# A change to a kernel

A Trainium2 kernel in raw Bass. Each change is traced through the code before it is run; then its result is given, and at the end why.

## The inputs

From the reference program:

~~~python
kernel_name = 'mk_seq_preln_d1_jaxref_r4_7a21b0'
_drawn_inputs = setup_inputs
def setup_inputs(seed: int=0):
    np.random.seed(seed)
    _w = jnp.asarray
    def _L0_attn_setup():
        import jax, jax.numpy as jnp
        import numpy as np
        N_EMBD = 256
        N_HEAD = 16
        HEAD = N_EMBD // N_HEAD
        key = jax.random.key(seed)
        ks = jax.random.split(key, 6)
        B, S = (4, 512)
        scale = 1.0 / np.sqrt(N_EMBD)
        return {'x': jax.random.normal(ks[0], (B, S, N_EMBD), dtype=jnp.float32), 'Wq': jax.random.normal(ks[1], (N_EMBD, N_EMBD), dtype=jnp.float32) * scale, 'Wk': jax.random.normal(ks[2], (N_EMBD, N_EMBD), dtype=jnp.float32) * scale, 'Wv': jax.random.normal(ks[3], (N_EMBD, N_EMBD), dtype=jnp.float32) * scale, 'Wo': jax.random.normal(ks[4], (N_EMBD, N_EMBD), dtype=jnp.float32) * scale, 'bo': jnp.zeros((N_EMBD,), dtype=jnp.float32)}
    _L0_attn_in = _L0_attn_setup()
    def _L0_ffn_setup():
        import jax, jax.numpy as jnp
        import numpy as np
        INT8_MAX = 127.0
        def _absmax_scale(x, axes):
            amax = jnp.max(jnp.abs(x), axis=axes, keepdims=True)
            return jnp.maximum(amax, 1e-12) / INT8_MAX
        key = jax.random.key(seed)
        k1, k2 = jax.random.split(key)
        lhs = jax.random.normal(k1, (4, 2048, 256), dtype=jnp.float32)
        rhs = jax.random.normal(k2, (256, 256), dtype=jnp.float32)
        return {'lhs': lhs, 'rhs': rhs}
    _L0_ffn_in = _L0_ffn_setup()
    _d = {'L0_attn_x': _L0_attn_in['x'], 'L0_attn_Wq': _L0_attn_in['Wq'], 'L0_attn_Wk': _L0_attn_in['Wk'], 'L0_attn_Wv': _L0_attn_in['Wv'], 'L0_attn_Wo': _L0_attn_in['Wo'], 'L0_attn_bo': _L0_attn_in['bo'], 'L0_ffn_rhs': _L0_ffn_in['rhs']}
    _x0 = _d['L0_attn_x']
    _d['L0_attn_x'] = jax.random.normal(jax.random.fold_in(jax.random.key(seed), 1), (4, 2048, 256), dtype=_x0.dtype)
    del _x0
    return _d
def setup_inputs(seed=0):
    import zlib
    import numpy as np
    out = dict(_drawn_inputs(seed))
    spreads = {'L0_attn_bo': (0.0, 0.1)}
    factors = {}
    for name, (base, spread) in spreads.items():
        noise = np.random.default_rng([zlib.crc32(name.encode()), seed]).standard_normal(out[name].shape)
        drawn = base * np.exp(spread * noise) if base else spread * noise
        out[name] = jnp.asarray(drawn.astype(out[name].dtype))
    for name, factor in factors.items():
        out[name] = (out[name] * factor).astype(out[name].dtype)
    return out
~~~

## The kernel

This version passes the check below. Parts that the changes do not touch are left out, as marked.

~~~python
import concourse.bass as bass
from concourse import mybir
from contextlib import ExitStack
F32 = mybir.dt.float32
BF16 = mybir.dt.bfloat16
ALU = mybir.AluOpType
ACT = mybir.ActivationFunctionType
AX = mybir.AxisListType
B, S, D = 4, 2048, 256
H, DH = 16, 16
P = 128
TOK = B * S
CH = 512
NCH = S // CH
TPC = CH // P
KC = D // P
G = 4
NG = H // G
ITS = B * NG
NT = S // P
PARTS = 3
TERMS = [(0, 0), (0, 1), (1, 0), (1, 1), (0, 2), (2, 0)]
ROWS = DH * len(TERMS)
STACK = ROWS + PARTS
NEG = -3.0e38
EPS = 1e-5
MAGIC = 12582912.0
SCALE = float(DH) ** -0.5
def chunk_pairs():
    return [(a, k) for k in reversed(range(NCH)) for a in reversed(range(k, NCH))]
MAX_ITEMS = [(h, a * TPC + t, k) for a, k in chunk_pairs() for t in range(TPC) for h in range(G)]
STEPS = [(c, kb) for c in reversed(range(NCH)) for kb in range(TPC * (c + 1))]
NMAX = len(MAX_ITEMS) + 2
NSTEP = len(STEPS)
LAG = 2
PRING = 4
def step_cols(c, kb):
    return max(0, kb - TPC * c) * P
def over_batches(eng, body):
    with eng.Fori(0, B - 1) as b:
        body(b, False)
    body(B - 1, True)
def hold(eng, sem, value, passed):
    eng.wait_ge(sem, value)
    eng.sem_inc(passed, 1)
def build(nc, x, Wq, Wk, Wv, Wo, bo, Wf, out):
    x_t = x.rearrange("b s d -> (b s) d")
    out_t = out.rearrange("b s d -> (b s) d")
    def dram(name, shape, dt):
        return nc.dram_tensor(name, shape, dt, kind="Internal").ap()
    qk_d = [dram("q_parts", (PARTS, B * D, S), BF16), dram("k_parts", (PARTS, B * D, S), BF16)]
    v_d = dram("v_ones", (ITS, P, NT, G * 32), F32)
    u_d = dram("unnormalised", (ITS * G, 32, S), F32)
    r_d = dram("inverse_sums", (ITS * G, S), F32)
    with ExitStack() as ctx:
        passed = {e: ctx.enter_context(nc.semaphore(f"passed_{e}")) for e in ("sp", "pool", "dve")}
        PS = ctx.enter_context(nc.psum_tensor("psum", [P, 8, 512], F32))
        identf = ctx.enter_context(nc.sbuf_tensor("identf", [P, P], F32))
        identb = ctx.enter_context(nc.sbuf_tensor("identb", [P, P], BF16))
        mask = ctx.enter_context(nc.sbuf_tensor("mask", [P, CH], F32))
        eps = ctx.enter_context(nc.sbuf_tensor("eps", [P, 1], F32))
        constants(nc, passed, identf, identb, mask, eps)
        project(nc, passed, x_t, Wq, Wk, Wv, qk_d, v_d, PS, identf, eps)
        attend(nc, passed, qk_d, v_d, u_d, r_d, PS, identb, mask)
        finish(nc, passed, x_t, Wo, bo, Wf, u_d, r_d, out_t, PS, identf, identb, eps)
def constants(nc, passed, identf, identb, mask, eps):
    with ExitStack() as ctx:
        set_ = ctx.enter_context(nc.semaphore("c_set"))
        done = ctx.enter_context(nc.semaphore("c_done"))
        block = ctx.enter_context(nc.Block())
        @block.gpsimd
        def _(pool):
            nc.gpsimd.memset(identf[:], 0.0).then_inc(set_, 1)
            nc.gpsimd.memset(identb[:], 0.0).then_inc(set_, 1)
            nc.gpsimd.memset(mask[:], 0.0).then_inc(set_, 1)
            nc.gpsimd.memset(eps[:], EPS).then_inc(done, 1)
            hold(pool, set_, 3, passed["pool"])
            for m in (identf, identb):
                nc.gpsimd.affine_select(out=m[:], in_=m[:], compare_op=ALU.not_equal, fill=1.0, base=0,
                                        pattern=[[-1, P]], channel_multiplier=1).then_inc(done, 1)
            nc.gpsimd.affine_select(out=mask[:, CH - P:], in_=mask[:, CH - P:], compare_op=ALU.is_ge, fill=NEG,
                                    base=0, pattern=[[-1, P]], channel_multiplier=1).then_inc(done, 1)
            hold(pool, done, 4, passed["pool"])
def project(nc, passed, x_t, Wq, Wk, Wv, qk_d, v_d, PS, identf, eps):
    ctx = ExitStack()
    with ctx:
        def sb(name, shape, dt=F32):
            return ctx.enter_context(nc.sbuf_tensor(name, shape, dt))
        def sem(name):
            return ctx.enter_context(nc.semaphore(name))
# ... lines 91 to 97 left out
        rstd = [sb(f"rstd{s}", [P, TPC]) for s in range(2)]
        part = [[sb(f"part{s}{i}", [P, 2, KC, CH], BF16) for i in range(PARTS)] for s in range(2)]
        rest = [sb(f"rest{s}", [P, 2, KC, CH]) for s in range(2)]
        vst = [sb(f"vst{s}", [P, TPC, H, 32]) for s in range(2)]
# ... lines 102 to 119 left out
        STORES = 2 * PARTS + NG
        block = ctx.enter_context(nc.Block())
        def ahead(b, c, k):
            return b + (c + k) // NCH, (c + k) % NCH
        @block.sync
        def _(sp):
            def load(b, c):
                sp.dma_start(xs[c % 2][:], x_t[bass.ds((b * NCH + c) * CH, CH), :]
                             .rearrange("(t p) d -> p t d", p=P)).then_inc(x_in[c % 2], 16)
            for s in range(2):
                sp.sem_inc(stored[s], 16)
            hold(sp, ones_set, 2, passed["sp"])
            load(0, 0)
            for t, src in zip(w, (Wq, Wk, Wv)):
                sp.dma_start(t[:], src.rearrange("(k p) n -> p k n", p=P)).then_inc(w_in, 16)
            load(0, 1)
            def batch(b, last):
                for c in range(NCH):
                    n, s = b * NCH + c, c % 2
                    if not (last and c + 2 >= NCH):
                        hold(sp, xn_ready, n + 1, passed["sp"])
                        load(*ahead(b, c, 2))
                    hold(sp, lo_ready, n * 2 + 2, passed["sp"])
                    for i in range(2):
                        for p in range(PARTS):
                            sp.dma_start(qk_d[i][p, bass.ds(b * D, D), c * CH:(c + 1) * CH]
                                         .rearrange("(o r) t -> r o t", r=P),
                                         part[s][p][:, i]).then_inc(stored[s], 16)
                    hold(sp, v_staged, n + 2, passed["sp"])
                    for g in range(NG):
                        sp.dma_start(v_d[bass.ds(b * NG + g, 1), :, c * TPC:(c + 1) * TPC, :]
                                     .rearrange("o p k d -> (o p) k d"),
                                     vst[s][:, :, g * G:(g + 1) * G, :].rearrange("p t h d -> p t (h d)")
                                     ).then_inc(stored[s], 16)
            over_batches(sp, batch)
            for s in range(2):
                hold(sp, stored[s], 16 + B * NCH // 2 * 16 * STORES, passed["sp"])
        @block.vector
        def _(dve):
            def layernorm(b, c):
                n, s = b * NCH + c, c % 2
                dve.wait_ge(tposed, n + 1)
                dve.wait_ge(x_in[s], (b * 2 + c // 2 + 1) * 16)
                for t in range(TPC):
                    i = nc.vector.bn_stats(stats[s][:, t, :], xs[s][:, t, :])
                i.then_inc(stats_done, 1)
                hold(dve, stats_done, n + 1, passed["dve"])
                for t in range(TPC):
                    i = nc.vector.bn_aggr(mv[s][:, t, :], stats[s][:, t, :])
                i.then_inc(var_ready, 1)
                dve.wait_ge(std_ready, n + 1)
                nc.vector.reciprocal(rstd[s][:], std[s][:]).then_inc(rstd_ready, 1)
                dve.wait_ge(rstd_ready, n + 1)
                for t in range(TPC):
                    i = nc.vector.tensor_scalar(xn[s][:, t, :], xs[s][:, t, :], mv[s][:, t, 0:1],
                                                rstd[s][:, t:t + 1], ALU.subtract, ALU.mult)
                i.then_inc(xn_ready, 1)
            def split(b, c):
                n, s = b * NCH + c, c % 2
                dve.wait_ge(stored[s], (b * 2 + c // 2) * (16 * STORES) + 16)
                for i in range(2):
                    dve.wait_ge(hi_ready, n * 2 + i + 1)
                    nc.vector.tensor_tensor(rest[s][:, i], PS[:, 2 + 2 * i:4 + 2 * i, :], part[s][0][:, i],
                                            ALU.subtract).then_inc(rest_ready, 1)
                for i in range(2):
                    dve.wait_ge(mid_ready, n * 2 + i + 1)
                    nc.vector.tensor_tensor(part[s][2][:, i], rest[s][:, i], part[s][1][:, i],
                                            ALU.subtract).then_inc(lo_ready, 1)
            for s in range(2):
                nc.vector.memset(vst[s][:, :, :, DH:32], 1.0).then_inc(ones_set, 1)
            dve.sem_inc(rest_ready, 2)
            layernorm(0, 0)
            def batch(b, last):
                for c in range(NCH):
                    if not (last and c + 1 >= NCH):
                        layernorm(*ahead(b, c, 1))
                    split(b, c)
            over_batches(dve, batch)
        @block.scalar
        def _(act):
            def root(b, c):
                n, s = b * NCH + c, c % 2
                act.wait_ge(var_ready, n + 1)
                nc.scalar.activation(std[s][:], mv[s][:, :, 1], ACT.Sqrt, bias=eps[:, 0:1]).then_inc(std_ready, 1)
            def take_xT(b, c):
                n, s = b * NCH + c, c % 2
                act.wait_ge(v_ready, n)
                act.wait_ge(tposed, n + 3)
                nc.scalar.copy(xnT[s][:], PS[:, 0:2, :]).then_inc(xT_ready, 1)
            act.sem_inc(v_staged, 1)
            root(0, 0)
            act.wait_ge(tposed, 3)
            nc.scalar.copy(xnT[0][:], PS[:, 0:2, :]).then_inc(xT_ready, 1)
            def batch(b, last):
                for c in range(NCH):
                    n, s = b * NCH + c, c % 2
                    more = not (last and c + 1 >= NCH)
                    if more:
                        root(*ahead(b, c, 1))
                    act.wait_ge(stored[s], (b * 2 + c // 2) * (16 * STORES) + 16)
                    for i in range(2):
                        act.wait_ge(qk_ready, n * 2 + i + 1)
                        nc.scalar.copy(part[s][0][:, i], PS[:, 2 + 2 * i:4 + 2 * i, :]).then_inc(hi_ready, 1)
                    if more:
                        take_xT(*ahead(b, c, 1))
                    for i in range(2):
                        act.wait_ge(rest_ready, n * 2 + i + 3)
                        nc.scalar.copy(part[s][1][:, i], rest[s][:, i]).then_inc(mid_ready, 1)
                    act.wait_ge(v_ready, n + 2)
                    nc.scalar.copy(vst[s][:, :, :, 0:DH],
                                   PS[:, 6:8, :].rearrange("p b (t h d) -> p (b t) h d", h=H, d=DH)
                                   ).then_inc(v_staged, 1)
            over_batches(act, batch)
        @block.tensor
        def _(pe):
            def transpose(b, c):
                n, s = b * NCH + c, c % 2
                pe.wait_ge(xn_ready, n + 1)
                for f in range(KC):
                    for t in range(TPC):
                        i = nc.tensor.transpose(PS[:, f, t * P:(t + 1) * P], xn[s][:, t, f * P:(f + 1) * P],
                                                identf[:])
                i.then_inc(tposed, 1)
            pe.sem_inc(tposed, 2)
            pe.sem_inc(v_ready, 1)
            transpose(0, 0)
            pe.wait_ge(w_in, 48)
            def batch(b, last):
                for c in range(NCH):
                    n, s = b * NCH + c, c % 2
                    pe.wait_ge(xT_ready, n + 1)
                    for i in range(2):
                        pe.wait_ge(rest_ready, n * 2 + i + 1)
                        for o in range(KC):
                            for k in range(KC):
                                m = nc.tensor.matmul(PS[:, 2 + 2 * i + o, :], w[i][:, k, o * P:(o + 1) * P],
                                                     xnT[s][:, k, :], start=k == 0, stop=k == KC - 1)
                        m.then_inc(qk_ready, 1)
                    if not (last and c + 1 >= NCH):
                        transpose(*ahead(b, c, 1))
                    pe.wait_ge(v_staged, n + 1)
                    for t in range(TPC):
                        for k in range(KC):
                            m = nc.tensor.matmul(PS[:, 6 + t // 2, (t % 2) * D:(t % 2 + 1) * D],
                                                 xnT[s][:, k, t * P:(t + 1) * P], w[2][:, k, :],
                                                 start=k == 0, stop=k == KC - 1)
                    m.then_inc(v_ready, 1)
            over_batches(pe, batch)
def attend(nc, passed, qk_d, v_d, u_d, r_d, PS, identb, mask):
    ctx = ExitStack()
    SN = G * S // P
    with ctx:
        def sb(name, shape, dt=F32):
            return ctx.enter_context(nc.sbuf_tensor(name, shape, dt))
        def sem(name):
            return ctx.enter_context(nc.semaphore(name))
        Q = [sb(f"Q{p}", [STACK, G, S], BF16) for p in range(2)]
        K = [sb(f"K{p}", [STACK, G, S], BF16) for p in range(2)]
        V = [sb(f"V{p}", [P, NT, G * 32]) for p in range(2)]
        prob = [sb(f"prob{s}", [P, G, CH]) for s in range(PRING)]
        ust = [sb(f"ust{s}", [P, CH]) for s in range(2)]
        junk = [sb(f"junk{s}", [P, CH], BF16) for s in range(3)]
        pmax = sb("pmax", [P, G, NT, NCH])
        negm = sb("negm", [P, 2, 2 * NT])
        negr = sb("negr", [P, 2, 2 * NT])
        mparts = sb("mparts", [P, 2, PARTS, 2 * NT], BF16)
        sums = sb("sums", [P, SN])
        inv = sb("inv", [P, SN])
        mT = sb("mT", [PARTS * 2 * NT, 2, P], BF16)
        chunk_in = [[sem(f"chunk_in{p}{c}") for c in range(NCH)] for p in range(2)]
        init = sem("init")
        mrows_in = sem("mrows_in")
        sums_in = sem("sums_in")
        inv_ready = sem("inv_ready")
        r_stored = sem("r_stored")
        s_ready = sem("s_ready")
        exp_done = sem("exp_done")
        masked = sem("masked")
        p_free = sem("p_free")
        u_ready = sem("u_ready")
        u_staged = sem("u_staged")
        u_stored = [sem(f"u_stored{s}") for s in range(2)]
        mx_ready = sem("mx_ready")
        mx_free = sem("mx_free")
        comb = sem("comb")
        mp_ready = sem("mp_ready")
        mT_ready = sem("mT_ready")
        LOADS = 2 * len(TERMS) + 1
        COMB = 4
        MROWS = 16 * 2 * PARTS
        block = ctx.enter_context(nc.Block())
        RING = 3
        SB, UB, MB = 0, RING, RING + 2
        NS = NSTEP * G
        def score_slot(p, i):
            return ((1 - p) * NS + i) % RING
        def last_user(p, i):
            n = (1 - p) * NS + i
            back = next(b for b in range(1, 2 * RING) if (n - b) % (2 * NS) % RING == score_slot(p, i))
            return i - back
        def iterations(eng, body, pairs=ITS // 2 - 1):
            body(0, 0)
            with eng.Fori(0, pairs) as j:
                body(j, 1)
                body(j + 1, 0)
            for it in range(2 * pairs + 1, ITS):
                body(it // 2, it % 2)
        def exists(j, p, k):
            return not isinstance(j, int) or 0 <= 2 * j + p + k < ITS
        def before(j, p):
            return (j, 0) if p == 1 else (j - 1, 1)
        def after(j, p):
            return (j, 1) if p == 0 else (j + 1, 0)
        @block.sync
        def _(sp):
            def load(j, p, c):
                it = j * 2 + p
                cols = slice(c * CH, (c + 1) * CH)
                for st, i in ((Q[p], 0), (K[p], 1)):
                    for t, term in enumerate(TERMS):
                        sp.dma_start(st[t * DH:(t + 1) * DH, :, cols],
                                     qk_d[i][term[i], bass.ds(it * (G * DH), G * DH), cols]
                                     .rearrange("(h d) t -> d h t", d=DH)).then_inc(chunk_in[p][c], 16)
                sp.dma_start(V[p][:, c * TPC:(c + 1) * TPC, :],
                             v_d[bass.ds(it, 1), :, c * TPC:(c + 1) * TPC, :]
                             .rearrange("o p k d -> (o p) k d")).then_inc(chunk_in[p][c], 16)
            def max_rows(j, p):
                it = j * 2 + p
                hold(sp, mT_ready, it + 1, passed["sp"])
                for a in range(2):
                    for i in range(PARTS):
                        sp.dma_start(Q[p][ROWS + i:ROWS + i + 1, 2 * a:2 * a + 2, :]
                                     .rearrange("p h (q n) -> p (h q) n", n=P),
                                     mT[i * 2 * NT:(i + 1) * 2 * NT, a, :]).then_inc(mrows_in, 16)
            def sums_to(it):
                hold(sp, r_stored, it * 16 + 16, passed["sp"])
                sp.dma_start(sums[:], u_d[bass.ds(it * G, G), DH, :].rearrange("h (a n) -> h a n", n=SN)
                             ).then_inc(sums_in, 16)
            def inverses_from(it):
                hold(sp, inv_ready, it + 1, passed["sp"])
                sp.dma_start(r_d[bass.ds(it * G, G), :].rearrange("h (a n) -> (h a) n", n=SN),
                             inv[:]).then_inc(r_stored, 16)
            sp.sem_inc(r_stored, 16)
            for s in range(2):
                sp.sem_inc(u_stored[s], 16)
            for p in range(2):
                for c in reversed(range(NCH)):
                    load(0, p, c)
            max_rows(0, 0)
            def body(j, p):
                it = j * 2 + p
                for ci, c in enumerate(reversed(range(NCH))):
                    hold(sp, u_staged, it * NCH + ci + 3, passed["sp"])
                    sp.dma_start(u_d[bass.ds(it * G, G), :, c * CH:(c + 1) * CH].rearrange("h r t -> (h r) t"),
                                 ust[ci % 2][:]).then_inc(u_stored[ci % 2], 16)
                    if exists(j, p, 2):
                        load(j + 1, p, c)
                    if ci == 0 and exists(j, p, -1):
                        for s in range(2):
                            hold(sp, u_stored[s], it * 32 + 16, passed["sp"])
                        sums_to(it - 1)
                    if ci == 1:
                        if exists(j, p, -1):
                            inverses_from(it - 1)
                        if exists(j, p, 1):
                            max_rows(*after(j, p))
            iterations(sp, body, ITS // 2 - 2)
            for s in range(2):
                hold(sp, u_stored[s], 16 + ITS * NCH // 2 * 16, passed["sp"])
            sums_to(ITS - 1)
            inverses_from(ITS - 1)
            hold(sp, r_stored, ITS * 16 + 16, passed["sp"])
        @block.tensor
        def _(pe):
            def max_tile(j, p, k):
                it = j * 2 + p
                pe.wait_ge(mx_free, it * NMAX + k + 1)
                bank = PS[:, MB + k % RING, :]
                if k >= len(MAX_ITEMS):
                    a = k - len(MAX_ITEMS)
                    if a == 0:
                        pe.wait_ge(mp_ready, it + 1)
                    nc.tensor.transpose(bank.bitcast(BF16)[0:PARTS * 2 * NT, 0:P],
                                        mparts[:, a].rearrange("p x q -> p (x q)"), identb[:]
                                        ).then_inc(mx_ready, 1)
                    return
                h, qt, kc = MAX_ITEMS[k]
                if k % (G * TPC) == 0:
                    for c in {qt // TPC, kc}:
                        pe.wait_ge(chunk_in[p][c], (j + 1) * (16 * LOADS))
                n = CH if kc < qt // TPC else (qt % TPC + 1) * P
                nc.tensor.matmul(bank[:, 0:n], Q[p][0:ROWS, h, qt * P:(qt + 1) * P],
                                 K[p][0:ROWS, h, kc * CH:kc * CH + n], start=True, stop=True
                                 ).then_inc(mx_ready, 1)
            def values(j, p, k):
                it = j * 2 + p
                c, kb = STEPS[k]
                lo = step_cols(c, kb)
                ci = NCH - 1 - c
                if kb == 0:
                    pe.wait_ge(u_staged, it * NCH + ci + 1)
                pe.wait_ge(exp_done, it * NS + (k + 1) * G + RING)
                if kb >= TPC * c:
                    pe.wait_ge(masked, it * NT + ci * TPC + kb - TPC * c + 1)
                last = kb == TPC * (c + 1) - 1
                for h in range(G):
                    m = nc.tensor.matmul(PS[32 * h:32 * h + 32, UB + ci % 2, lo:CH], V[p][:, kb, 32 * h:32 * h + 32],
                                         prob[k % PRING][:, h, 0:CH - lo], start=kb == 0, stop=last,
                                         skip_group_check=True)
                m.then_inc(p_free, 1)
            spread = 35
            cols = [CH - step_cols(*s) for s in STEPS]
            cost = [70 + (CH if k < q // TPC else (q % TPC + 1) * P) for h, q, k in MAX_ITEMS]
            upto = [sum(sum(cost[:n + 1]) * sum(cols[:spread]) <= sum(cost) * sum(cols[:k + 1])
                        for n in range(len(cost))) for k in range(NSTEP)]
            def body(j, p):
                it = j * 2 + p
                nj, np_ = after(j, p)
                more = exists(j, p, 1)
                pe.wait_ge(mrows_in, it * MROWS + MROWS)
                if not more:
                    for c in range(NCH):
                        pe.wait_ge(chunk_in[p][c], (j + 1) * (16 * LOADS))
                done = 0
                for k, (c, kb) in enumerate(STEPS):
                    todo = list(range(done, upto[k])) if more else []
                    done = upto[k]
                    if more and k == spread + 1:
                        todo += range(len(MAX_ITEMS), NMAX)
                    lo = step_cols(c, kb)
                    for h in range(G):
                        i = k * G + h
                        pe.wait_ge(exp_done, it * NS + last_user(p, i) + 1 + RING)
                        nc.tensor.matmul(PS[:, SB + score_slot(p, i), 0:CH - lo], K[p][:, h, kb * P:(kb + 1) * P],
                                         Q[p][:, h, c * CH + lo:(c + 1) * CH], start=True, stop=True
                                         ).then_inc(s_ready, 1)
                        if todo:
                            max_tile(nj, np_, todo.pop(0))
                        if h == 1:
                            if k >= LAG:
                                values(j, p, k - LAG)
                            elif exists(j, p, -1):
                                values(*before(j, p), NSTEP + k - LAG)
                    for i in todo:
                        max_tile(nj, np_, i)
                if not more:
                    for k in range(NSTEP - LAG, NSTEP):
                        values(j, p, k)
            pe.sem_inc(p_free, PRING)
            pe.wait_ge(init, 3)
            for k in range(NMAX):
                max_tile(0, 0, k)
            iterations(pe, body)
        @block.scalar
        def _(act):
            act.sem_inc(exp_done, RING)
            act.sem_inc(u_staged, 2)
            ends = [k for k, (c, kb) in enumerate(STEPS) if kb == TPC * (c + 1) - 1]
            def take(j, p, ci):
                it = j * 2 + p
                act.wait_ge(p_free, it * NSTEP + PRING + ends[ci] + 1)
                act.wait_ge(u_stored[ci % 2], it * 32 + ci // 2 * 16 + 16)
                nc.scalar.copy(ust[ci % 2][:], PS[:, UB + ci % 2, :]).then_inc(u_staged, 1)
            def body(j, p):
                it = j * 2 + p
                for k, (c, kb) in enumerate(STEPS):
                    n = CH - step_cols(c, kb)
                    act.wait_ge(p_free, it * NSTEP + k + 1)
                    for h in range(G):
                        i = k * G + h
                        act.wait_ge(s_ready, it * NS + i + 1)
                        nc.scalar.activation(prob[k % PRING][:, h, 0:n], PS[:, SB + score_slot(p, i), 0:n],
                                             ACT.Exp, scale=SCALE).then_inc(exp_done, 1)
                    if k - LAG in ends:
                        take(j, p, ends.index(k - LAG))
                    if k == LAG - 1 and exists(j, p, -1):
                        take(*before(j, p), NCH - 1)
                if not exists(j, p, 1):
                    take(j, p, NCH - 1)
            iterations(act, body)
        @block.gpsimd
        def _(pool):
            for p in range(2):
                nc.gpsimd.memset(K[p][ROWS:STACK, :, :], 1.0).then_inc(init, 1)
            def body(j, p):
                it = j * 2 + p
                for k, (c, kb) in enumerate(STEPS):
                    if kb < TPC * c:
                        continue
                    hold(pool, exp_done, it * NS + (k + 1) * G + RING, passed["pool"])
                    d = prob[k % PRING][:, :, 0:P]
                    nc.gpsimd.affine_select(out=d, in_=d, compare_op=ALU.is_ge, fill=0.0, base=0,
                                            pattern=[[0, G], [1, P]], channel_multiplier=-1).then_inc(masked, 1)
            iterations(pool, body)
        @block.vector
        def _(dve):
            def invert(it):
                dve.wait_ge(sums_in, it * 16 + 16)
                dve.wait_ge(r_stored, it * 16 + 16)
                nc.vector.reciprocal(inv[:], sums[:]).then_inc(inv_ready, 1)
            def maxima(j, p, sums_of=None):
                it = j * 2 + p
                n_diag = 0
                for k, (h, qt, kc) in enumerate(MAX_ITEMS):
                    if sums_of is not None and k == len(MAX_ITEMS) * 5 // 8:
                        invert(sums_of)
                    if kc < qt // TPC:
                        dve.wait_ge(mx_ready, it * NMAX + k + 1)
                    else:
                        hold(dve, mx_ready, it * NMAX + k + 1, passed["dve"])
                    bank = PS[:, MB + k % RING, :]
                    o = pmax[:, h, qt, kc:kc + 1]
                    if kc < qt // TPC:
                        nc.vector.tensor_reduce(o, bank, axis=AX.X, op=ALU.max).then_inc(mx_free, 1)
                    else:
                        n = (qt % TPC + 1) * P
                        nc.vector.tensor_tensor_reduce(out=junk[n_diag % 3][:, 0:n], in0=bank[:, 0:n],
                                                       in1=mask[:, CH - n:CH], scale=1.0, scalar=NEG, op0=ALU.add,
                                                       op1=ALU.max, accum_out=o).then_inc(mx_free, 1)
                        n_diag += 1
                dve.wait_ge(mx_free, it * NMAX + len(MAX_ITEMS) + RING)
                neg = negm[:].rearrange("p a q -> p (a q)")
                nc.vector.tensor_reduce(neg, pmax[:].rearrange("p h q c -> p (h q) c"), axis=AX.X, op=ALU.max,
                                        negate=True).then_inc(comb, 1)
                dve.wait_ge(comb, it * COMB + 1)
                nc.vector.tensor_copy(mparts[:, :, 0, :], negm[:]).then_inc(comb, 1)
                dve.wait_ge(comb, it * COMB + 2)
                nc.vector.tensor_tensor(negr[:], negm[:], mparts[:, :, 0, :], ALU.subtract).then_inc(comb, 1)
                dve.wait_ge(comb, it * COMB + 3)
                nc.vector.tensor_copy(mparts[:, :, 1, :], negr[:]).then_inc(comb, 1)
                dve.wait_ge(comb, it * COMB + 4)
                nc.vector.tensor_tensor(mparts[:, :, 2, :], negr[:], mparts[:, :, 1, :],
                                        ALU.subtract).then_inc(mp_ready, 1)
                if exists(j, p, -1):
                    dve.wait_ge(mrows_in, it * MROWS)
                for a in range(2):
                    k = len(MAX_ITEMS) + a
                    dve.wait_ge(mx_ready, it * NMAX + k + 1)
                    i = nc.vector.tensor_copy(mT[:, a, :],
                                              PS[:, MB + k % RING, :].bitcast(BF16)[0:PARTS * 2 * NT, 0:P])
                    i.then_inc(mx_free, 1)
                dve.wait_ge(mx_free, it * NMAX + NMAX + RING)
                dve.sem_inc(mT_ready, 1)
            dve.sem_inc(mx_free, RING)
            nc.vector.memset(pmax[:], NEG).then_inc(init, 1)
            dve.wait_ge(init, 3)
            maxima(0, 0)
            def body(j, p):
                prev = j * 2 + p - 1 if exists(j, p, -1) else None
                if exists(j, p, 1):
                    maxima(*after(j, p), sums_of=prev)
                else:
                    invert(prev)
            iterations(dve, body)
            invert(ITS - 1)
def finish(nc, passed, x_t, Wo, bo, Wf, u_d, r_d, out_t, PS, identf, identb, eps):
    ctx = ExitStack()
    with ctx:
        def sb(name, shape, dt=F32):
            return ctx.enter_context(nc.sbuf_tensor("f_" + name, shape, dt))
        def sem(name):
            return ctx.enter_context(nc.semaphore("f_" + name))
        wo = sb("wo", [P, KC, D])
        wf = sb("wf", [P, KC, D])
        wfT = sb("wfT", [P, KC, D])
        wqT = sb("wqT", [P, KC, D], BF16)
        wq = sb("wq", [P, KC, D], BF16)
        wamax = sb("wamax", [P, KC])
        wscale = sb("wscale", [P, KC])
        winv = sb("winv", [P, KC])
        wsb = sb("wsb", [P, KC, P])
        wsc = sb("wsc", [P, D])
        bo_in = sb("bo_in", [1, D])
        bo_rest = sb("bo_rest", [1, D])
        bo_row = sb("bo_row", [1, PARTS, 2, D], BF16)
        bo3 = sb("bo3", [PARTS, 2 * D], BF16)
        ones3 = sb("ones3", [PARTS, P], BF16)
        xs = [sb(f"x{s}", [P, TPC, D]) for s in range(4)]
        us = [sb(f"us{s}", [P, KC, CH]) for s in range(4)]
        rs = [sb(f"rs{s}", [P, KC, CH]) for s in range(4)]
        oT = [sb(f"oT{s}", [P, KC, CH]) for s in range(2)]
        x1 = [sb(f"x1{s}", [P, TPC, D]) for s in range(4)]
        hn = [sb(f"hn{s}", [P, TPC, D]) for s in range(2)]
        hq = [sb(f"hq{s}", [P, TPC, D]) for s in range(2)]
        hr = [sb(f"hr{s}", [P, TPC, D]) for s in range(2)]
        hi = [sb(f"hi{s}", [P, TPC, D], BF16) for s in range(2)]
        hT = [sb(f"hT{s}", [P, KC, CH], BF16) for s in range(2)]
# ... lines 607 to 639 left out
        LOADS = 1 + 2 * KC
        YB, TB, ZB = 0, 4, 6
        block = ctx.enter_context(nc.Block())
        def steps(eng, step, peeled=1):
            for c in range(NCH):
                step(-1, c)
            with eng.Fori(0, B - peeled) as b:
                for c in range(NCH):
                    step(b, c)
            for b in range(B - peeled, B):
                for c in range(NCH):
                    step(b, c)
        def ahead(b, c, k, do):
            b2, c2 = b + (c + k) // NCH, (c + k) % NCH
            if not isinstance(b2, int) or 0 <= b2 < B:
                do(b2, c2)
        @block.sync
        def _(sp):
            def load(b, c):
                n, s = b * NCH + c, c % 4
                hold(sp, x1_ready, n + 1, passed["sp"])
                hold(sp, y_ready, n + 1, passed["sp"])
                for o in range(KC):
                    heads = bass.ds(b * H + o * (P // DH), P // DH)
                    sp.dma_start(us[s][:, o, :], u_d[heads, 0:DH, c * CH:(c + 1) * CH]).then_inc(x_in[s], 16)
                    src = r_d[heads, c * CH:(c + 1) * CH].unsqueeze(1).to_broadcast([P // DH, DH, CH])
                    sp.dma_start(rs[s][:, o, :], src).then_inc(x_in[s], 16)
                sp.dma_start(xs[s][:], x_t[bass.ds(n * CH, CH), :]
                             .rearrange("(t p) d -> p t d", p=P)).then_inc(x_in[s], 16)
            def store(b, c):
                n, s = b * NCH + c, c % 2
                hold(sp, yo_ready, n + 5, passed["sp"])
                sp.dma_start(out_t[bass.ds(n * CH, CH), :].rearrange("(t p) d -> p t d", p=P),
                             yo[s][:]).then_inc(out_done[s], 16)
            sp.dma_start(wf[:], Wf.rearrange("(k p) n -> p k n", p=P)).then_inc(w_in, 16)
            sp.dma_start(bo_in[:], bo.rearrange("(o n) -> o n", o=1)).then_inc(w_in, 16)
            for s in range(2):
                sp.sem_inc(out_done[s], 16)
            load(0, 0)
            sp.dma_start(wo[:], Wo.rearrange("(k p) n -> p k n", p=P)).then_inc(w_in, 16)
            load(0, 1)
            hold(sp, bo_parts, 8, passed["sp"])
            sp.dma_start(bo3[:], bo_row[:].rearrange("o p h n -> o p (h n)")).then_inc(bo3_in, 16)
            def step(b, c):
                ahead(b, c, 0, store)
                ahead(b, c, 6, load)
            steps(sp, step, peeled=2)
            for s in range(2):
                hold(sp, out_done[s], 16 + B * NCH // 2 * 16, passed["sp"])
        @block.gpsimd
        def _(pool):
            def divide(b, c):
                n = b * NCH + c
                hold(pool, x_in[c % 4], (b + 1) * (16 * LOADS), passed["pool"])
                hold(pool, y_ready, n + 1, passed["pool"])
                nc.gpsimd.tensor_tensor(oT[c % 2][:], us[c % 4][:], rs[c % 4][:], ALU.mult).then_inc(oT_ready, 1)
            def residual(b, c):
                n, s = b * NCH + c, c % 2
                hold(pool, tmp_ready, n + 2, passed["pool"])
                hold(pool, out_done[s], (b * 2 + c // 2) * 16 + 16, passed["pool"])
                nc.gpsimd.tensor_tensor(yo[s][:], tmp[s][:], x1[c % 4][:], ALU.add).then_inc(yo_ready, 1)
            pool.sem_inc(oT_ready, 2)
            pool.sem_inc(yo_ready, 4)
            def step(b, c):
                ahead(b, c, 4, divide)
                ahead(b, c, 0, residual)
            steps(pool, step)
        @block.tensor
        def _(pe):
            def out_proj_half(b, c, second=False):
                n, s = b * NCH + c, c % 2
                if not second:
                    pe.wait_ge(x1_ready, n + 3)
                bank = PS[:, YB + 2 * s + second, :]
                nc.tensor.matmul(bank, ones3[:], bo3[:], start=True, stop=False,
                                 skip_group_check=True)
                if not second:
                    pe.wait_ge(oT_ready, n + 3)
                for t in range(2):
                    for k in range(KC):
                        m = nc.tensor.matmul(bank[:, t * D:(t + 1) * D],
                                             oT[s][:, k, (2 * second + t) * P:(2 * second + t + 1) * P], wo[:, k, :],
                                             start=False, stop=k == KC - 1, skip_group_check=True)
                if second:
                    m.then_inc(y_ready, 1)
            def transpose(b, c):
                n, s = b * NCH + c, c % 2
                pe.wait_ge(hi_ready, n + 1)
                pe.wait_ge(hT_ready, n + 1)
                for f in range(KC):
                    for t in range(TPC):
                        i = nc.tensor.transpose(
                            PS[:, TB, :].bitcast(BF16)[:, (f * TPC + t) * P:(f * TPC + t + 1) * P],
                            hi[s][:, t, f * P:(f + 1) * P], identb[:])
                i.then_inc(hT_ps, 1)
            def ffn(b, c):
                n, s = b * NCH + c, c % 2
                pe.wait_ge(hT_ready, n + 2)
                pe.wait_ge(tmp_ready, n + 1)
                for t in range(TPC):
                    for k in range(KC):
                        m = nc.tensor.matmul(PS[:, ZB + t // 2, (t % 2) * D:(t % 2 + 1) * D],
                                             hT[s][:, k, t * P:(t + 1) * P], wq[:, k, :],
                                             start=k == 0, stop=k == KC - 1)
                m.then_inc(z_ready, 1)
            pe.sem_inc(y_ready, 2)
            pe.wait_ge(w_in, 48)
            for o in range(KC):
                for k in range(KC):
                    i = nc.tensor.transpose(PS[:, TB + 1, o * D + k * P:o * D + (k + 1) * P],
                                            wf[:, k, o * P:(o + 1) * P], identf[:])
            i.then_inc(wpe, 1)
            pe.wait_ge(wt, 7)
            for k in range(KC):
                for o in range(KC):
                    i = nc.tensor.transpose(PS[:, ZB, :].bitcast(BF16)[:, k * D + o * P:k * D + (o + 1) * P],
                                            wqT[:, o, k * P:(k + 1) * P], identb[:])
            i.then_inc(wpe, 1)
            for o in range(KC):
                i = nc.tensor.matmul(PS[:, ZB + 1, o * P:(o + 1) * P], wsb[:, o, :], identf[:],
                                     start=True, stop=True)
            i.then_inc(wpe, 1)
            pe.wait_ge(bo3_in, 16)
            pe.wait_ge(wt, 9)
            def step(b, c):
                ahead(b, c, 0, transpose)
                ahead(b, c, 3, out_proj_half)
                ahead(b, c, 0, ffn)
                ahead(b, c, 3, lambda b, c: out_proj_half(b, c, True))
            steps(pe, step)
        @block.scalar
        def _(act):
            def root(b, c):
                n, s = b * NCH + c, c % 4
                act.wait_ge(var_ready, n + 1)
                nc.scalar.activation(std[s][:], mv[s][:, :, 1], ACT.Sqrt, bias=eps[:, 0:1]).then_inc(std_ready, 1)
            def normalise(b, c):
                n, s = b * NCH + c, c % 4
                act.wait_ge(shift_ready, n + 1)
                for t in range(TPC):
                    i = nc.scalar.activation(hn[c % 2][:, t, :], x1[s][:, t, :], ACT.Identity,
                                             scale=rstd[s][:, t:t + 1], bias=shift[s][:, t:t + 1])
                i.then_inc(hn_ready, 1)
            def over_scale(b, c):
                n, s = b * NCH + c, c % 4
                act.wait_ge(inv_ready, n + 1)
                for t in range(TPC):
                    i = nc.scalar.activation(hq[c % 2][:, t, :], hn[c % 2][:, t, :], ACT.Copy,
                                             scale=inv[s][:, t:t + 1])
                i.then_inc(hq_ready, 1)
            def take_hT(b, c):
                n, s = b * NCH + c, c % 2
                act.wait_ge(hT_ps, n + 1)
                nc.scalar.copy(hT[s][:].rearrange("p k t -> p (k t)"),
                               PS[:, TB, :].bitcast(BF16)).then_inc(hT_ready, 1)
            act.sem_inc(hT_ready, 1)
            def step(b, c):
                ahead(b, c, 0, take_hT)
                ahead(b, c, 2, root)
                ahead(b, c, 1, over_scale)
                ahead(b, c, 2, normalise)
            steps(act, step)
        @block.vector
        def _(dve):
            dve.sem_inc(x1_ready, 4)
            dve.sem_inc(tmp_ready, 1)
            nc.vector.memset(ones3[:], 1.0).then_inc(bo_parts, 1)
            dve.wait_ge(w_in, 48)
# ... lines 808 to 857 left out
            def one_over_std(b, c):
                n, s = b * NCH + c, c % 4
                dve.wait_ge(std_ready, n + 1)
                nc.vector.reciprocal(rstd[s][:], std[s][:]).then_inc(rstd_ready, 1)
                dve.wait_ge(rstd_ready, n + 1)
                nc.vector.scalar_tensor_tensor(out=shift[s][:], in0=mv[s][:, :, 0], scalar=-1.0, in1=rstd[s][:],
                                               op0=ALU.mult, op1=ALU.mult).then_inc(shift_ready, 1)
# ... lines 865 to 874 left out
            def integers(b, c):
                n, s = b * NCH + c, c % 2
                dve.wait_ge(hq_ready, n + 1)
                nc.vector.tensor_scalar(hr[s][:], hq[s][:], MAGIC, MAGIC - 127.0, ALU.add, ALU.max
                                        ).then_inc(rounded, 1)
                dve.wait_ge(rounded, n + 1)
                nc.vector.tensor_scalar(hi[s][:], hr[s][:], MAGIC + 127.0, MAGIC, ALU.min, ALU.subtract
                                        ).then_inc(hi_ready, 1)
            def scaled(b, c):
                n, s = b * NCH + c, c % 2
                dve.wait_ge(z_ready, n + 1)
                dve.wait_ge(yo_ready, n + 3)
                for t in range(TPC):
                    i = nc.vector.scalar_tensor_tensor(
                        out=tmp[s][:, t, :], in0=PS[:, ZB + t // 2, (t % 2) * D:(t % 2 + 1) * D],
                        scalar=scale[c % 4][:, t:t + 1], in1=wsc[:], op0=ALU.mult, op1=ALU.mult)
                i.then_inc(tmp_ready, 1)
            def step(b, c):
                ahead(b, c, 2, add_x)
                ahead(b, c, 1, row_scales)
                ahead(b, c, 2, one_over_std)
                ahead(b, c, 0, scaled)
                ahead(b, c, 1, integers)
            steps(dve, step)
_INS = ['L0_attn_x', 'L0_attn_Wq', 'L0_attn_Wk', 'L0_attn_Wv', 'L0_attn_Wo', 'L0_attn_bo', 'L0_ffn_rhs']
def kernel(**inputs):
# ... lines 901 to 906 left out
    for name in _INS:
        a = _np.ascontiguousarray(inputs[name])
        arrays[f"in_{name}"] = a
        args.append(nc.dram_tensor(f"in_{name}", a.shape, _mybir.dt.from_np(a.dtype), kind="ExternalInput").ap())
    out = nc.dram_tensor("out_0", (B, S, D), F32, kind="ExternalOutput").ap()
    build(nc, *args, out)
    r = _run(nc, [arrays], core_ids=[0])
    return r.results[0]["out_0"]
~~~

## The check

Each version is built for the chip and then run in the instruction-level simulator with its race detector on. The run must end, and the outputs must be finite and agree with the reference within bounds. A version can fail by a data race, a semaphore race, a deadlock, NaN or inf, wrong values, a read of memory that it has not written, or a refusal by the build. The simulator fills memory that was never written with NaN and refuses most reads of bytes that still belong to an earlier tile.

## Change 1, to the kernel above

~~~diff
--- before.py
+++ after.py
@@ -34,6 +34,8 @@
 NSTEP = len(STEPS)
 LAG = 2
 PRING = 4
+SPREAD = 35
+EARLY = 24
 def step_cols(c, kb):
     return max(0, kb - TPC * c) * P
 def over_batches(eng, body):
@@ -278,7 +280,7 @@
         V = [sb(f"V{p}", [P, NT, G * 32]) for p in range(2)]
         prob = [sb(f"prob{s}", [P, G, CH]) for s in range(PRING)]
         ust = [sb(f"ust{s}", [P, CH]) for s in range(2)]
-        junk = [sb(f"junk{s}", [P, CH], BF16) for s in range(3)]
+        junk = [sb(f"junk{s}", [P, CH], BF16) for s in range(NCH)]
         pmax = sb("pmax", [P, G, NT, NCH])
         negm = sb("negm", [P, 2, 2 * NT])
         negr = sb("negr", [P, 2, 2 * NT])
@@ -308,8 +310,9 @@
         COMB = 4
         MROWS = 16 * 2 * PARTS
         block = ctx.enter_context(nc.Block())
-        RING = 3
-        SB, UB, MB = 0, RING, RING + 2
+        RING, UBANKS = 3, 1
+        MRING = 8 - RING - UBANKS
+        SB, UB, MB = 0, RING, RING + UBANKS
         NS = NSTEP * G
         def score_slot(p, i):
             return ((1 - p) * NS + i) % RING
@@ -317,6 +320,9 @@
             n = (1 - p) * NS + i
             back = next(b for b in range(1, 2 * RING) if (n - b) % (2 * NS) % RING == score_slot(p, i))
             return i - back
+        def max_slot(p, k):
+            assert 2 * NMAX % MRING == 0
+            return MB + (p * NMAX + k) % MRING
         def iterations(eng, body, pairs=ITS // 2 - 1):
             body(0, 0)
             with eng.Fori(0, pairs) as j:
@@ -394,7 +400,7 @@
             def max_tile(j, p, k):
                 it = j * 2 + p
                 pe.wait_ge(mx_free, it * NMAX + k + 1)
-                bank = PS[:, MB + k % RING, :]
+                bank = PS[:, max_slot(p, k), :]
                 if k >= len(MAX_ITEMS):
                     a = k - len(MAX_ITEMS)
                     if a == 0:
@@ -417,35 +423,40 @@
                 lo = step_cols(c, kb)
                 ci = NCH - 1 - c
                 if kb == 0:
-                    pe.wait_ge(u_staged, it * NCH + ci + 1)
+                    pe.wait_ge(u_staged, it * NCH + ci + 3 - UBANKS)
                 pe.wait_ge(exp_done, it * NS + (k + 1) * G + RING)
                 if kb >= TPC * c:
                     pe.wait_ge(masked, it * NT + ci * TPC + kb - TPC * c + 1)
                 last = kb == TPC * (c + 1) - 1
                 for h in range(G):
-                    m = nc.tensor.matmul(PS[32 * h:32 * h + 32, UB + ci % 2, lo:CH], V[p][:, kb, 32 * h:32 * h + 32],
+                    m = nc.tensor.matmul(PS[32 * h:32 * h + 32, UB + ci % UBANKS, lo:CH], V[p][:, kb, 32 * h:32 * h + 32],
                                          prob[k % PRING][:, h, 0:CH - lo], start=kb == 0, stop=last,
                                          skip_group_check=True)
                 m.then_inc(p_free, 1)
-            spread = 35
             cols = [CH - step_cols(*s) for s in STEPS]
             cost = [70 + (CH if k < q // TPC else (q % TPC + 1) * P) for h, q, k in MAX_ITEMS]
-            upto = [sum(sum(cost[:n + 1]) * sum(cols[:spread]) <= sum(cost) * sum(cols[:k + 1])
-                        for n in range(len(cost))) for k in range(NSTEP)]
+            upto = [EARLY + sum(sum(cost[EARLY:n + 1]) * sum(cols[:SPREAD]) <= sum(cost[EARLY:]) * sum(cols[:k + 1])
+                                for n in range(EARLY, len(cost))) for k in range(NSTEP)]
             def body(j, p):
                 it = j * 2 + p
                 nj, np_ = after(j, p)
                 more = exists(j, p, 1)
+                early = list(range(EARLY)) if exists(j, p, 2) else []
                 pe.wait_ge(mrows_in, it * MROWS + MROWS)
                 if not more:
                     for c in range(NCH):
                         pe.wait_ge(chunk_in[p][c], (j + 1) * (16 * LOADS))
-                done = 0
+                done = EARLY
                 for k, (c, kb) in enumerate(STEPS):
                     todo = list(range(done, upto[k])) if more else []
                     done = upto[k]
-                    if more and k == spread + 1:
+                    if more and k == SPREAD + 1:
                         todo += range(len(MAX_ITEMS), NMAX)
+                    todo = [(nj, np_, i) for i in todo]
+                    if k > SPREAD + 1:
+                        n = -(-len(early) // (NSTEP - k))
+                        todo += [(j + 1, p, i) for i in early[:n]]
+                        early = early[n:]
                     lo = step_cols(c, kb)
                     for h in range(G):
                         i = k * G + h
@@ -454,14 +465,14 @@
                                          Q[p][:, h, c * CH + lo:(c + 1) * CH], start=True, stop=True
                                          ).then_inc(s_ready, 1)
                         if todo:
-                            max_tile(nj, np_, todo.pop(0))
+                            max_tile(*todo.pop(0))
                         if h == 1:
                             if k >= LAG:
                                 values(j, p, k - LAG)
                             elif exists(j, p, -1):
                                 values(*before(j, p), NSTEP + k - LAG)
                     for i in todo:
-                        max_tile(nj, np_, i)
+                        max_tile(*i)
                 if not more:
                     for k in range(NSTEP - LAG, NSTEP):
                         values(j, p, k)
@@ -469,6 +480,8 @@
             pe.wait_ge(init, 3)
             for k in range(NMAX):
                 max_tile(0, 0, k)
+            for k in range(EARLY):
+                max_tile(0, 1, k)
             iterations(pe, body)
         @block.scalar
         def _(act):
@@ -479,7 +492,7 @@
                 it = j * 2 + p
                 act.wait_ge(p_free, it * NSTEP + PRING + ends[ci] + 1)
                 act.wait_ge(u_stored[ci % 2], it * 32 + ci // 2 * 16 + 16)
-                nc.scalar.copy(ust[ci % 2][:], PS[:, UB + ci % 2, :]).then_inc(u_staged, 1)
+                nc.scalar.copy(ust[ci % 2][:], PS[:, UB + ci % UBANKS, :]).then_inc(u_staged, 1)
             def body(j, p):
                 it = j * 2 + p
                 for k, (c, kb) in enumerate(STEPS):
@@ -527,17 +540,17 @@
                         dve.wait_ge(mx_ready, it * NMAX + k + 1)
                     else:
                         hold(dve, mx_ready, it * NMAX + k + 1, passed["dve"])
-                    bank = PS[:, MB + k % RING, :]
+                    bank = PS[:, max_slot(p, k), :]
                     o = pmax[:, h, qt, kc:kc + 1]
                     if kc < qt // TPC:
                         nc.vector.tensor_reduce(o, bank, axis=AX.X, op=ALU.max).then_inc(mx_free, 1)
                     else:
                         n = (qt % TPC + 1) * P
-                        nc.vector.tensor_tensor_reduce(out=junk[n_diag % 3][:, 0:n], in0=bank[:, 0:n],
+                        nc.vector.tensor_tensor_reduce(out=junk[n_diag % len(junk)][:, 0:n], in0=bank[:, 0:n],
                                                        in1=mask[:, CH - n:CH], scale=1.0, scalar=NEG, op0=ALU.add,
                                                        op1=ALU.max, accum_out=o).then_inc(mx_free, 1)
                         n_diag += 1
-                dve.wait_ge(mx_free, it * NMAX + len(MAX_ITEMS) + RING)
+                dve.wait_ge(mx_free, it * NMAX + len(MAX_ITEMS) + MRING)
                 neg = negm[:].rearrange("p a q -> p (a q)")
                 nc.vector.tensor_reduce(neg, pmax[:].rearrange("p h q c -> p (h q) c"), axis=AX.X, op=ALU.max,
                                         negate=True).then_inc(comb, 1)
@@ -556,11 +569,11 @@
                     k = len(MAX_ITEMS) + a
                     dve.wait_ge(mx_ready, it * NMAX + k + 1)
                     i = nc.vector.tensor_copy(mT[:, a, :],
-                                              PS[:, MB + k % RING, :].bitcast(BF16)[0:PARTS * 2 * NT, 0:P])
+                                              PS[:, max_slot(p, k), :].bitcast(BF16)[0:PARTS * 2 * NT, 0:P])
                     i.then_inc(mx_free, 1)
-                dve.wait_ge(mx_free, it * NMAX + NMAX + RING)
+                dve.wait_ge(mx_free, it * NMAX + NMAX + MRING)
                 dve.sem_inc(mT_ready, 1)
-            dve.sem_inc(mx_free, RING)
+            dve.sem_inc(mx_free, MRING)
             nc.vector.memset(pmax[:], NEG).then_inc(init, 1)
             dve.wait_ge(init, 3)
             maxima(0, 0)
~~~

### Trace

1. Hunks in order:
   - New constants `SPREAD = 35` and `EARLY = 24`.
   - `junk` grows from 3 to 4 buffers (1 KiB more per partition).
   - `RING, UBANKS = 3, 1` and `MRING = 4`: score banks 0-2, U bank 3, max banks 4-7.
   - `max_slot(p, k)` replaces `MB + k % RING` on PE and DVE.
   - `values` waits `u_staged` one higher and uses bank `UB + ci % UBANKS`.
   - `upto` starts from tile 24.
   - PE `body` gains `early` tiles of iteration it+2 under `exists(j, p, 2)`, and `todo` now holds triples.
   - PE prologue: 24 tiles of (0, 1).
   - ACT `take` reads the single U bank.
   - DVE: slots, `len(junk)`, and `MRING` in the waits and the initial credit.

2. Sizes. `MAX_ITEMS` has 10 pairs × 4 × 4 = 160 entries, so NMAX = 162. STEPS is 16+12+8+4 = 40, so NS = 160. ITS = 16. The assert gives 324 % 4 = 0. Slots: p=0, k=161 gives bank 4+1; p=1, k=0 gives 162 % 4 = 2, bank 6; p=1, k=161 gives bank 7; the next p=0, k=0 gives bank 4. The ring is continuous.

3. Is a max bank overwritten before DVE has read it? PE waits `mx_free, it * NMAX + k + 1`, and the initial credit is 4, so global tile n needs n-3 real frees, which includes tile n-4, the last user of that bank. The DVE tail waits become `+ MRING`, so they mean 160 and 162 real frees. The sums agree, and a PSUM bank is not shared by two engines here.

4. Junk: diagonal tile k waits `mx_ready` for k, which implies that tile k-4 is free. Four buffers give a reuse distance of at least four tiles. Each `maxima` has 64 diagonal tiles, and 64 % 4 = 0, so the restart at `n_diag = 0` keeps that distance. Closed.

5. Does one U bank still have ordered accesses? Chunk n = it*4+ci starts after `u_staged >= n + 2`. The semaphore starts at 2 and gains one per `take`, so all n earlier takes have finished. `take` itself waits `p_free` for the chunk's last `values`. The four heads write different quadrants, and `kb == 0` has `lo = 0`, so `start` covers the whole width. Data and bank order hold.

6. Can the higher `u_staged` wait lock PE and ACT? Chunk 0 ends at step 15. PE issues `values(15)` in step 17. ACT takes after the exps of step 17, whose scores PE has all issued before step 18. `values(16)` is in step 18 and can be met. Across iterations, `values(39)` is in step 1, ACT takes at k == 1, and `values(0)` of the new iteration is in step 2. No cycle.

7. Does the new `upto` run past DVE's `invert` at tile 100? DVE blocks there until `sums_in`, which SP issues after take 0, around step 17. PE can issue through tile 103 before that. Costs: the first 24 tiles cost 6240 + 8*582 = 10896 of 80832, leaving 69936. Columns through step 17 are 8448 of 16000, a budget of 36926. Tiles 24-95 cost 35760 and two more fit, so `upto[17] = 98`. Step 18 gives 101 and step 19 gives 105. Tile 104 comes in step 19, after the scores that take 0 depends on. A stall is possible, but no cycle forms.

8. Order of the early tiles. `upto[34]` is 160, the two transposes go at step 36, and steps 37, 38 and 39 each add 8 early tiles (ceil(24/3), 16/2, 8/1). All 24 go out after tile 161 of it+1, which is the order in which DVE consumes them. DVE reaches them in `maxima(it+2)` before its tile 100, with no need of a later PE action. The prologue tiles of (0,1) match DVE's `body(0, 0)`; both initial loads precede SP's first `max_rows`.

9. Are the operands of the early tiles loaded? Tiles 0-15 are pair (3,3) and 16-23 are pair (3,2), so chunks 3 and 2 are needed. In body `it`, SP loads chunk 3 of it+2 after take 0 and chunk 2 after take 1, both before step 37's needs, and these loads precede SP's `max_rows` for ci == 1. PE waits `chunk_in[p][c], (j' + 1) * (16 * LOADS)` with LOADS = 13, that is (j'+1)*208, where j' = j+1. For it=0: j'=1 needs 416, which is initial 208 plus the load of body 0. Middle trip it=6 (j=3): needs 5*208 = 1040, which is initial plus the loads of bodies 0, 2, 4 and 6. Both are met.

10. What happens on the last trips? `exists` returns True for any non-int `j`: `return not isinstance(j, int) or ...`. PE calls `iterations(pe, body)` with the default `pairs = ITS // 2 - 1 = 7`. `over_batches` runs `Fori(0, B - 1)` and then `body(B - 1, True)`, so the end is exclusive. The PE loop therefore has j = 0..6, and its last call is `body(j + 1, 0)` = (7, 0), it = 14. The int tail is only `range(15, 16)`. In it = 14 `j` is a loop value, so `exists(j, p, 2)` is True although 14 + 2 = 16 does not exist.

11. Does something supply iteration 16? SP calls `iterations(sp, body, ITS // 2 - 2)`, so pairs = 6: the loop covers it = 1..12, and its = 13, 14, 15 are ints. There `exists(7, 0, 2)` tests 16 < 16 and is False, so no load is issued. `chunk_in[0][3]` gets 208 from the initial load and 208 from each of the bodies 0, 2, ..., 12, seven of them: 8*208 = 1664.

12. PE at it = 14, step 37: `max_tile(8, 0, 0)`. Its `mx_free` wait is 16*162+1 = 2593. DVE reaches 4 + 16*162 = 2596 once `maxima(7, 1)` is done, so this wait passes. Next, k % 16 == 0 gives `pe.wait_ge(chunk_in[0][3], 9*208 = 1872)`. The semaphore stops at 1664. Nothing else increments it. PE stops inside step 37 of iteration 14.

13. Followers: the remaining scores of it = 14 are never issued, ACT waits on `s_ready`, Pool on `exp_done`, SP on `u_staged`, and the block never ends. Even with that wait met, tile 4 of iteration 16 would need 2597 frees against 2596, because DVE has no `maxima` for iteration 16.

14. Other places: `todo.pop(0)` now unpacks triples in both uses. Loading chunks 3 and 2 early does not touch columns that the remaining c=0 scores read. `early` is empty for it = 15.

15. Forecast: rings, junk, the U bank and the middle trips hold. The guard on `early` is True in the peeled-too-late loop trip it = 14, and PE then waits for 1872 on a semaphore that ends at 1664. This is certain on every schedule, and no earlier fault was found, so the run should hang.

Verdict before the run: it deadlocks (chance of passing: 3 in 100).

### Result

The version deadlocked.

~~~text
DeadlockException: Deadlock detected!
simulate(): machine quiescent with 8 timeline(s) still parked — deadlock:
  The program has branches, so an instruction said to be still to come may never run.
  Core 0: PE is stuck at I-6260 (Matmult, kernel.py:417): chunk_in03 (Sem128) is 1664 and must be >= 1872. Everything found on this core that adds to it has run; SP I-1666 (DMACopy, kernel.py:349) is the last in program order.
  Core 0: PL is stuck at I-9539 (EventSemaphore, just before kernel.py:524): exp_done (Sem139) is 2392 and must be >= 2395. ACT I-7377 (Activation, kernel.py:504) adds 1 on each pass of its loop, and ACT is stuck in that loop at I-8893; 479 more instructions would add to it.
  Core 0: ACT is stuck at I-8893 (Activation, kernel.py:504): s_ready (Sem138) is 2389 and must be >= 2390. PE I-3250 (Matmult, kernel.py:464) adds 1 on each pass of its loop, and PE is stuck in that loop at I-6260; 479 more instructions would add to it.
  Core 0: SP is stuck at I-1926 (EventSemaphore, just before kernel.py:379): u_staged (Sem143) is 60 and must be >= 61. ACT I-7419 (TensorCopy, kernel.py:495) adds 1 on each pass of its loop, and ACT is stuck in that loop at I-8893; 12 more instructions would add to it.
  Core 0: DVE is stuck at I-11925 (EventSemaphore, just before kernel.py:532): sums_in (Sem135) is 224 and must be >= 240. SP I-1940 (DMACopy, kernel.py:362) would add 16, but comes 9 instructions after I-1926, where SP is stuck; 1 more instruct
~~~

## Trying a fix

Steps 10 to 12 found it: PE's 1872 on `chunk_in03` is the wait of nonexistent iteration 16, against a final 1664. PE must leave its loop as early as SP, whose `ITS // 2 - 2` makes iteration 14 an int. Other engines ask `exists` only about neighbours.

~~~diff
--- before.py
+++ after.py
@@ -483,5 +483,5 @@
             for k in range(EARLY):
                 max_tile(0, 1, k)
-            iterations(pe, body)
+            iterations(pe, body, ITS // 2 - 2)
         @block.scalar
         def _(act):
~~~

PE's iterations 13, 14 and 15 now get int `j`. `exists(6, 1, 2)` stays True, so body 13 issues 24 tiles of iteration 15; `exists(7, 0, 2)` is False, so body 14 adds none and continues at tile 24. The 16 * 162 tiles match DVE's. The cost is two more unrolled bodies. The stopped run never reached the tail or `finish`, where a hidden fault could remain, but none shows in the printed code. Chance of passing: 93 in 100.

The patched version passed the check.

The run confirms the repair in the simulator; the patched version was not run on a chip. The patch cures the fault with no new wait and gives up only one trip of PE's loop, whose two bodies, iterations 13 and 14, are now unrolled. The cause says "Other engines ask `exists` only about neighbours". SP also asks `exists(j, p, 2)` before its load; its earlier exit already makes that test exact. The try also says that the stopped run never reached the tail. That holds for PE, but SP was stuck in its unrolled body of iteration 14 and DVE in that of iteration 15. ACT, Pool and DVE need no mend. No hunk was tested alone.

## Why change 1 failed

A wait above everything that its semaphore can receive never ends. This rule comes from the code and the message. The Trainium skill's page on debugging hangs names unsatisfiable semaphore waits as a cause of hangs, so a chip would hang too (not run).

Before the change, PE looked only one iteration ahead and one back, and its last loop trip has both neighbours. The late exit was therefore harmless.

The trace in hindsight. The forecast was right, and steps 10 to 12 decided it.

Step 3 has false words. It says "a PSUM bank is not shared by two engines here". Banks 4 to 7 are written by PE and read by DVE; the ordering by `mx_ready` and `mx_free` keeps them apart, as that step's own count shows. Step 14 says that `todo.pop(0)` unpacks triples in both uses; the pop occurs once, and the other unpacking is `max_tile(*i)`.

The pass of the patched version, which differs from the failing one only in PE's `pairs`, settles for the simulator the doubts on the four-bank ring, `junk` and the single U bank, and shows that a stall near tile 100, if there is one, does not lock the run. Step 13's second shortage, 2597 against 2596, was not run; the patched version issues no tile of iteration 16, so it lacks it. No step rested on left-out lines.

To carry over. When an engine's body starts to look two iterations ahead under a guard that is always True for loop values, check that the last iteration run inside the loop, plus two, still exists, and that the engine issuing the matching loads decides the same for every iteration.
